# A change to a kernel

A Trainium2 kernel in raw Bass. Each change is traced through the code before it is run; then its result is given, and at the end why.

## The inputs

From the reference program:

~~~python
kernel_name = 'mk_sandwich_d1_jaxref_r8_345f2d'
~~~

The reference program's inputs, by name, type and shape:

~~~text
L0_attn_x: float32 [4, 256, 256]
L0_attn_norm_w: float32 [256]
L0_attn_in_proj_w: float32 [1024, 256]
L0_attn_conv_w: float32 [512, 1, 4]
L0_attn_conv_b: float32 [512]
L0_attn_x_proj_w: float32 [33, 512]
L0_attn_dt_w: float32 [512, 1]
L0_attn_dt_b: float32 [512]
L0_attn_A_log: float32 [512, 16]
L0_attn_D_param: float32 [512]
L0_attn_out_proj_w: float32 [256, 512]
L0_ffn_router_weight: float32 [32, 256]
L0_ffn_e_bias: float32 [32]
L0_ffn_Wg: float32 [32, 176, 256]
L0_ffn_Wu: float32 [32, 176, 256]
L0_ffn_Wd: float32 [32, 256, 176]
L0_ffn_sWg: float32 [352, 256]
L0_ffn_sWu: float32 [352, 256]
L0_ffn_sWd: float32 [256, 352]
~~~

## The kernel

This version passes the check below. Parts that the changes do not touch are left out, as marked.

~~~python
import math
from contextlib import ExitStack
import concourse.bass as bass
import numpy as np
from concourse import mybir
ALU = mybir.AluOpType
ACT = mybir.ActivationFunctionType
AX = mybir.AxisListType
F32 = mybir.dt.float32
F32R = mybir.dt.float32r
BF16 = mybir.dt.bfloat16
P = 128
BATCH, SEQ, D = 4, 256, 256
TOK = BATCH * SEQ
NT = TOK // P
HALF = 512
NH = TOK // HALF
TPH = NT // NH
KD = D // P
DI = 512
NQ = DI // P
NS = 16
KC = 4
NX = 2 * NS + 1
EPS = 1e-5
E, I, SI = 32, 176, 352
NG, TKG, TOPK = 8, 4, 8
GE = E // NG
SCALE = 2.5
NBS = (SI + P - 1) // P
NBE = E * I // P
assert NBE * P == E * I
NB = NBS + NBE
WB = 2 * KD * P + D
RING = 3
assert NBS == RING
LEAD = NH * NBS
TAIL = NB % RING
assert TAIL == 2
GROUP = math.gcd(I, P)
GPE, GPB = I // GROUP, P // GROUP
GATE_BANK, UP_BANK = (4, 7), (5, 6)
ROUTER_BANK = UP_BANK[1]
SUM_PLACE = [(0, 0), (0, D), (2, 0), (2, D), (4, 0), (5, 0), (6, 0), (7, 0)]
LOGIT_BANK = (ROUTER_BANK, 1)
IN_ORDER = (0, 1, 2, 4, 3, 5, 6, 7)
IN_SLOT = (2, 3, 0, 2, 1, 0, 3, 2)
QUARTER = TOK // 4
WARM0, WARM1, WARM2, WARM3 = 6, 8, 5, 6
MARK, NO_SCORE = -3.0e38, 3.0e38
OFF_NW = 0
OFF_CONV = OFF_NW + KD
OFF_CB = OFF_CONV + NQ * KC
OFF_XP = OFF_CB + NQ
OFF_DTW = OFF_XP + NQ * NX
OFF_DTB = OFF_DTW + NQ
OFF_AL = OFF_DTB + NQ
OFF_DP = OFF_AL + NQ * NS
OFF_RW = OFF_DP + NQ
NPAR = OFF_RW + KD * E
def experts_of(block):
    lo, hi = block * P, (block + 1) * P
    return [(e, max(e * I, lo) - lo, min((e + 1) * I, hi) - lo) for e in range(lo // I, (hi - 1) // I + 1)]
def build(nc, x, w_in, params, w_out, e_bias, w_moe, ident_d, sel_row_d, sel_c_d, out):
    with ExitStack() as ctx:
        def sb(name, shape, dt=F32):
            return ctx.enter_context(nc.sbuf_tensor(name, shape, dt))
        def sem(name):
            return ctx.enter_context(nc.semaphore(name))
        x_sb = sb("x_sb", [P, NT, D])
        x1 = sb("x1", [P, NT, D])
        wout = sb("wout", [P, NQ, D])
        par = sb("par", [P, NPAR])
        idn = sb("idn", [P, P])
        eb = sb("eb", [P, E])
        stats = sb("stats", [P, NT, 6])
        mv = sb("mv", [P, NT, 2])
        sd = sb("sd", [P, NT])
        rstd = sb("rstd", [P, NT])
        dv = sb("dv", [P, NT, 2])
        sdv = sb("sdv", [P, NT, 2])
        rdv = sb("rdv", [P, NT, 2])
        a_sb = sb("a_sb", [P, NQ * NS])
        xc = sb("xc", [P, NQ, TOK])
        sz = sb("sz", [P, NQ, TOK])
        ddiag = sb("ddiag", [P, NQ, P])
        selrow = sb("selrow", [NX, P])
        selc = sb("selc", [3 * 2 * NS, NS, P], BF16)
        with ExitStack() as early:
            def sbe(name, shape, dt=F32):
                return early.enter_context(nc.sbuf_tensor(name, shape, dt))
            xn = sbe("xn", [P, NT, D])
# ... lines 93 to 100 left out
        with ExitStack() as scanning:
            def sbs(name, shape, dt=F32):
                return scanning.enter_context(nc.sbuf_tensor(name, shape, dt))
# ... lines 104 to 114 left out
            with ExitStack() as splitting:
                cmid = splitting.enter_context(nc.sbuf_tensor("cmid", [2 * NS, TOK], BF16))
                cres = splitting.enter_context(nc.sbuf_tensor("cres", [2 * NS, 2, TOK], F32))
# ... lines 118 to 122 left out
        xn2 = sb("xn2", [P, NT, D])
        x2 = sb("x2", [P, NT, D])
# ... lines 125 to 137 left out
        ps = ctx.enter_context(nc.psum_tensor("ps", [P, 8, HALF], F32))
        def pair(k):
            return ps[:, 2 * k:2 * k + 2, :].rearrange("p a b -> p (a b)")
        cw_scratch = nc.dram_tensor("cw_scratch", [E * GPE, TOK], F32, kind="Internal").ap()
        cw_experts = nc.dram_tensor("cw_experts", [TPH, E, NH * P], F32, kind="Internal").ap()
        b_scratch = nc.dram_tensor("b_scratch", [NS, TOK], F32, kind="Internal").ap()
# ... lines 144 to 154 left out
        s_out = sem("out_stored")
# ... lines 156 to 212 left out
        s_sg = sem("silu_gate_ready")
        s_m1 = sem("gated_ready")
        s_h = sem("h_ready")
        s_hh = sem("h_high_ready")
        s_hl = sem("h_low_ready")
        s_wld = [sem(f"expert_weights_loaded{k}") for k in range(RING)]
        s_wh = sem("w_high_ready")
        s_wl = sem("w_low_ready")
        s_acc = sem("sums_copied")
        s_tp3 = sem("sums_transposed")
        s_var4 = sem("variance4_ready")
        s_sd4 = sem("deviation4_ready")
        s_fin = sem("final_ready")
        block = ctx.enter_context(nc.Block())
        @block.sync
        def _(sp):
            xt = x.rearrange("b s d -> (b s) d").rearrange("(t p) d -> p t d", p=P)
            def load_x(g):
                sp.dma_start(x_sb[:, g * TPH:(g + 1) * TPH, :], xt[:, g * TPH:(g + 1) * TPH, :]).then_inc(s_x[g], 16)
            def load_w_in(g):
                sp.dma_start(win[:, :, g * DI:(g + 1) * DI], w_in[:, :, g * DI:(g + 1) * DI]).then_inc(s_win[g], 16)
            load_x(0)
            sp.dma_start(idn[:], ident_d).then_inc(s_id, 16)
            sp.dma_start(par[:], params).then_inc(s_par, 16)
            load_x(1)
# ... lines 238 to 257 left out
            def load_weights(slot, b):
                sp.wait_ge(s_wl, b + (1 - RING))
                src = w_moe[bass.ds(b, 1), :, :].rearrange("p a w -> p (a w)") if in_loop(b) else w_moe[b]
                sp.dma_start(wraw[:, slot, :], src).then_inc(s_wld[slot], 16)
            def load_cw(slot, b):
                groups = bass.ds(GPB * b + -GPB * NBS, GPB) if in_loop(b) else slice(GPB * (b - NBS), GPB * (b - NBS + 1))
                src = cw_scratch[groups, :].rearrange("g (a t) -> g a t", a=1).to_broadcast([GPB, GROUP, TOK])
                sp.dma_start(cwrow[:, slot, :], src).then_inc(s_cwl[slot], 16)
# ... lines 266 to 270 left out
            for b in range(NBS, NBS + RING):
                for e, lo, hi in experts_of(b - NBS):
                    src = cw_experts[:, e, :].rearrange("t (a c) -> a t c", a=1).to_broadcast([hi - lo, TPH, NH * P])
                    sp.dma_start(cwrow[lo:hi, b % RING, :], src).then_inc(s_cwl[b % RING], 16)
            cw_out = cw_scratch.rearrange("(e k) (t c) -> t e k c", k=GPE, t=TPH)
            for t in range(TPH):
                src = cwT[t * E:(t + 1) * E, :, :].rearrange("e (a h) p -> e a (h p)", a=1).to_broadcast([E, GPE, NH * P])
                sp.dma_start(cw_out[t], src).then_inc(s_cwg, 16)
            sp.wait_ge(s_cwg, 16 * TPH)
            with sp.Fori(2, NB // RING) as m:
                for s in range(RING):
                    load_weights(s, RING * m + s)
                    sp.wait_ge(s_h, 2 * RING * m + 2 * (s + 1 - RING))
                    load_cw(s, RING * m + s)
            for b in range(NB - TAIL, NB):
                load_weights(b % RING, b)
                sp.wait_ge(s_h, 2 * (b + 1 - RING))
                load_cw(b % RING, b)
            ot = out.rearrange("b s d -> (b s) d").rearrange("(t p) d -> p t d", p=P)
            for g in range(NH):
                sp.wait_ge(s_fin, TPH * (g + 1))
                sp.dma_start(ot[:, g * TPH:(g + 1) * TPH, :], xn2[:, g * TPH:(g + 1) * TPH, :]).then_inc(s_out, 16)
            sp.wait_ge(s_out, 16 * NH)
        @block.tensor
        def _(pe):
            def keep_warm(n, bank, moving, cols):
                for _ in range(n):
                    nc.tensor.matmul(ps[:, bank, 0:cols], idn[:], moving, start=True, stop=True)
            pe.wait_ge(s_id, 16)
            keep_warm(WARM0, 7, idn[:], P)
            for g in range(NH):
                if g:
                    keep_warm(WARM1, 7, idn[:], P)
                for t in range(g * TPH, (g + 1) * TPH):
                    pe.wait_ge(s_xn, t + 1)
# ... lines 306 to 310 left out
            def in_proj(j):
                slot = IN_SLOT[j]
                rows = slice(j * P, (j + 1) * P)
                for h in range(NH):
                    if j == 0:
                        pe.wait_ge(s_xnl, KD * (h + 1))
# ... lines 317 to 322 left out
            def x_proj(j):
                pe.wait_ge(s_xc, j + 1)
                for h in range(NH):
                    mm = nc.tensor.matmul(ps[0:NX, 2 + h, :], par[:, OFF_XP + j * NX:OFF_XP + (j + 1) * NX],
                                          xc[:, j, h * HALF:(h + 1) * HALF], start=(j == 0), stop=(j == NQ - 1))
                mm.then_inc(s_xp, 1)
# ... lines 329 to 350 left out
            def c_bcast(n, wait):
                pe.wait_ge(*wait)
                for h in range(NH):
                    lhs = selc[:, n, :] if not in_loop(n) else selc[:, bass.ds(n, 1), :].rearrange("p a b -> p (a b)")
                    mm = nc.tensor.matmul(ps[:, 4 + h, :], lhs, c3[:, h * HALF:(h + 1) * HALF], start=True, stop=True)
                mm.then_inc(s_cb, 1)
            def y_skip(q, piece):
                cols = bass.ds(piece * QUARTER, QUARTER) if in_loop(piece) else slice(piece * QUARTER, (piece + 1) * QUARTER)
                nc.tensor.matmul(pair(3)[:, cols], ddiag[:, q, :], xc[:, q, cols], start=False, stop=False,
                                 skip_group_check=True)
            def y_add(slot, wait, first=False, last=False):
                pe.wait_ge(*wait)
                for h in range(NH):
                    mm = nc.tensor.matmul(ps[:, 6 + h, :], idn[:], hs[:, slot, h * HALF:(h + 1) * HALF],
                                          start=first, stop=last, skip_group_check=True)
                mm.then_inc(s_y, 1)
# ... lines 367 to 387 left out
            def out_proj(t, blocks):
                for q in blocks:
                    mm = nc.tensor.matmul(ps[:, t, 0:D], sz[:, q, t * P:(t + 1) * P], wout[:, q, :],
                                          start=(q == 0), stop=(q == NQ - 1))
                return mm
            def y_add_half(h):
                pe.wait_ge(s_hc, NS * NQ + h)
                nc.tensor.matmul(ps[:, 6 + h, :], idn[:], hs[:, 3, h * HALF:(h + 1) * HALF], start=False, stop=True,
                                 skip_group_check=True).then_inc(s_y, 1)
# ... lines 397 to 410 left out
            def transpose_xf(g):
                for t in range(g * TPH, (g + 1) * TPH):
                    pe.wait_ge(s_xf, t + 1)
                    for k in range(KD):
                        mm = nc.tensor.transpose(ps[:, 2 * k + g, (t % TPH) * P:(t % TPH + 1) * P],
                                                 xn2[:, t, k * P:(k + 1) * P], idn[:])
                mm.then_inc(s_tp2, 1)
            def logits(h):
                pe.wait_ge(s_xl, KD * (h + 1))
                pe.wait_ge(s_rwl, 1)
                cols = slice(h * HALF, (h + 1) * HALF)
                for k in range(KD):
                    for n, (w, r) in enumerate(((rwh, xfh), (rwh, xfl), (rwl, xfh))):
                        mm = nc.tensor.matmul(ps[0:E, LOGIT_BANK[h], :], w[:, k, :], r[:, k, cols],
                                              start=(k == 0 and n == 0), stop=(k == KD - 1 and n == 2))
                mm.then_inc(s_lg, 1)
            def transpose_scores():
                pe.wait_ge(s_sc, NH)
                for t in range(NT):
                    mm = nc.tensor.transpose(ps[:, ROUTER_BANK, t * E:(t + 1) * E], scoresT[:, t * P:(t + 1) * P],
                                             idn[0:E, 0:E])
                mm.then_inc(s_scT, 1)
            def transpose_combine():
                pe.wait_ge(s_cmb, 1)
                for h in range(NH):
                    mm = nc.tensor.transpose(ps[:, ROUTER_BANK, h * P:(h + 1) * P], rt[:, 0, h * P:(h + 1) * P], idn[:])
                mm.then_inc(s_cT, 1)
            def three(dst, w_cols, rhs_h, rhs_l, slot, start, stop):
                for n, (w, r) in enumerate(((wh, rhs_h), (wh, rhs_l), (wl, rhs_h))):
                    mm = nc.tensor.matmul(dst, w[:, slot, w_cols], r, start=(start and n == 0), stop=(stop and n == 2),
                                          skip_group_check=True)
                return mm
            def gate_up(half, par2, slot, b, step, up_bank, up_wait, first=False):
                cols = slice(half * HALF, (half + 1) * HALF)
                pe.wait_ge(s_wl, b + 1)
                if not first:
                    pe.wait_ge(s_sg, step - 1)
                for k in range(KD):
                    mm = three(ps[:, GATE_BANK[par2], :], slice(k * P, (k + 1) * P), xfh[:, k, cols], xfl[:, k, cols],
                               slot, k == 0, k == KD - 1)
                mm.then_inc(s_g, 1)
                if up_wait is not None:
                    pe.wait_ge(*up_wait)
                for k in range(KD):
                    mm = three(ps[:, up_bank, :], slice((KD + k) * P, (KD + k + 1) * P), xfh[:, k, cols],
                               xfl[:, k, cols], slot, k == 0, k == KD - 1)
                mm.then_inc(s_u, 1)
            def routed_gate_up(half, slot, b, step):
                gate_up(half, half, slot, b, step, UP_BANK[half], (s_h, step - 1))
            def down(half, par2, slot, steps, first, last):
                pe.wait_ge(s_hl, steps)
                for dblk in range(KD):
                    mm = three(ps[:, 2 * dblk + half, :], slice(2 * KD * P + dblk * P, 2 * KD * P + (dblk + 1) * P),
                               hh[:, par2, :], hl[:, par2, :], slot, first, last)
                mm.then_inc(s_d, 1)
            def shared_down(i):
                down(i // NBS, i % 2, i % NBS, i + 1, i % NBS == 0, False)
            transpose_xf(0)
            keep_warm(WARM3, 1, idn[:], P)
            pe.wait_ge(s_xl, KD)
            for i in range(LEAD):
                if i == NBS:
                    logits(1)
                    shared_down(i - 1)
                    transpose_scores()
                gate_up(i // NBS, i % 2, i % NBS, i % NBS, i, UP_BANK[0], (s_h, i) if i else None, i < 2)
                if i == 0:
                    logits(0)
                if i == NBS - 1:
                    transpose_xf(1)
                if i and i != NBS:
                    shared_down(i - 1)
            transpose_combine()
            gate_up(0, 0, 0, NBS, LEAD, UP_BANK[0], (s_h, LEAD))
            pe.wait_ge(s_cwT, 1)
            with pe.Fori(1, NB // RING) as m:
                for i in range(2 * RING):
                    prev, nxt = (i - 1) % (2 * RING), i + 1
                    down(prev % 2, prev % 2, prev // 2, 2 * RING * m + i, False, False)
                    routed_gate_up(nxt % 2, nxt // 2 % RING, RING * m + nxt // 2, 2 * RING * m + nxt)
            def transpose_sums(h):
                pe.wait_ge(s_acc, KD * (h + 1))
                for t in range(h * TPH, (h + 1) * TPH):
                    bank, col = SUM_PLACE[t]
                    for k in range(KD):
                        mm = nc.tensor.transpose(ps[:, bank, col + k * P:col + (k + 1) * P],
                                                 xc[:, k, t * P:(t + 1) * P], idn[:])
                    mm.then_inc(s_tp3, 1)
            first_step = 2 * (NB - TAIL)
            down(1, 1, (NB - TAIL - 1) % RING, first_step, False, False)
            for i in range(1, 2 * TAIL):
                b = NB - TAIL + i % TAIL
                gate_up(i // TAIL, i % 2, b % RING, b, first_step + i, UP_BANK[i % 2], (s_h, first_step + i - 1))
                down((i - 1) // TAIL, (i - 1) % 2, (NB - TAIL + (i - 1) % TAIL) % RING, first_step + i, False,
                     (i - 1) % TAIL == TAIL - 1)
            transpose_sums(0)
            down(1, 1, (NB - 1) % RING, 2 * NB, False, True)
            transpose_sums(1)
        @block.scalar
        def _(act):
            def deviations_x(g):
                ts = slice(g * TPH, (g + 1) * TPH)
                act.wait_ge(s_var, g + 1)
                nc.scalar.activation(sdv[:, ts, :], dv[:, ts, :], ACT.Sqrt).then_inc(s_sd, 1)
            def w_in_high(g):
                act.wait_ge(s_win[g], 16)
                nc.scalar.copy(winh[:, :, g * DI:(g + 1) * DI], win[:, :, g * DI:(g + 1) * DI]).then_inc(s_winh, 1)
            def xn_high(g):
                act.wait_ge(s_tp, g + 1)
                for k in range(KD):
                    nc.scalar.activation(xnh[:, k, g * HALF:(g + 1) * HALF], ps[:, 2 * g + k, :], ACT.Copy,
                                         scale=par[:, OFF_NW + k:OFF_NW + k + 1]).then_inc(s_xnh, 1)
            deviations_x(0)
            w_in_high(0)
# ... lines 525 to 529 left out
            def first_tap(j):
                slot = IN_SLOT[j]
                act.wait_ge(s_inp, IN_ORDER.index(j) + 1)
                if j >= 2:
                    act.wait_ge(s_xc, j - 1)
                nc.scalar.activation(cacc[:, j % 2, :], pair(slot), ACT.Identity,
                                     scale=par[:, OFF_CONV + j * KC + KC - 1:OFF_CONV + j * KC + KC],
                                     bias=par[:, OFF_CB + j:OFF_CB + j + 1]).then_inc(s_tap, 1)
            def silu_xc(j):
                act.wait_ge(s_conv, j + 1)
                nc.scalar.activation(xc[:, j, :], cacc[:, j % 2, :], ACT.Silu).then_inc(s_xc, 1)
            def silu_z(j):
                act.wait_ge(s_inp, IN_ORDER.index(NQ + j) + 1)
                nc.scalar.activation(sz[:, j, :], pair(IN_SLOT[NQ + j]), ACT.Silu).then_inc(s_z, 1)
            def softplus(q, steps=range(5)):
# ... lines 545 to 547 left out
                if 0 in steps:
                    if q:
                        act.wait_ge(s_dt, q)
                    nc.scalar.activation(sp_abs[:], row, ACT.Abs, scale=sc, bias=bi).then_inc(act_sp, 1)
                if 1 in steps:
                    act.wait_ge(act_sp, n + 1)
                    nc.scalar.activation(sp_exp[:], sp_abs[:], ACT.Exp, scale=-1.0).then_inc(act_sp, 1)
                if 2 in steps:
                    act.wait_ge(act_sp, n + 2)
                    nc.scalar.activation(sp_w[:], sp_exp[:], ACT.Identity, bias=1.0).then_inc(act_sp, 1)
                if 3 in steps:
                    nc.scalar.activation(sp_relu[:], row, ACT.Relu, scale=sc, bias=bi).then_inc(act_sp, 1)
                if 4 in steps:
                    act.wait_ge(act_sp, n + 3)
# ... lines 562 to 582 left out
            def decay(q, n, slot, wait):
                act.wait_ge(*wait)
                dst = pair(slot).rearrange("p (b s) -> p b s", b=BATCH)[:, :, 1:SEQ]
                src = dt[:, q % 2, :].rearrange("p (b s) -> p b s", b=BATCH)[:, :, 1:SEQ]
                sc = a_sb[:, bass.ds(n + NS * q, 1)] if in_loop(n) else a_sb[:, NS * q + n:NS * q + n + 1]
                nc.scalar.activation(dst, src, ACT.Exp, scale=sc).then_inc(s_da, 1)
            act.wait_ge(s_zero, 1)
            act.wait_ge(s_a, 1)
            act.wait_ge(s_xdt, 1)
            for q in range(NQ):
                act.wait_ge(s_dt, q + 1)
                for k in range(4):
                    u = NS * q + k
                    decay(q, k, k % 2, (s_scan, u - 1) if u >= 2 else (s_zero, 1))
                    if k and q + 1 < NQ:
                        softplus(q + 1, ((), (0,), (1, 2), (3, 4))[k])
# ... lines 599 to 601 left out
            def w_high(slot, wait_load, wait_down):
                act.wait_ge(s_wld[slot], wait_load)
                if wait_down is not None:
                    act.wait_ge(s_d, wait_down)
                nc.scalar.copy(wh[:, slot, :], wraw[:, slot, :]).then_inc(s_wh, 1)
            def deviation(g, s_v, s_dev):
                ts = slice(g * TPH, (g + 1) * TPH)
                act.wait_ge(s_v, g + 1)
                nc.scalar.activation(sd[:, ts], mv[:, ts, 1], ACT.Sqrt).then_inc(s_dev, 1)
            def x_high(g):
                act.wait_ge(s_tp2, g + 1)
                for k in range(KD):
                    nc.scalar.copy(xfh[:, k, g * HALF:(g + 1) * HALF], ps[:, 2 * k + g, :]).then_inc(s_xh, 1)
            def silu_gate(par2, step, first=False):
                act.wait_ge(s_g, step + 1)
                if not first:
                    act.wait_ge(s_h, step - 1)
                nc.scalar.activation(sg[:, par2, :], ps[:, GATE_BANK[par2], :], ACT.Silu).then_inc(s_sg, 1)
            def h_high(par2, step, first=False):
                act.wait_ge(s_h, step + 1)
                if not first:
                    act.wait_ge(s_d, step - 1)
                nc.scalar.copy(hh[:, par2, :], hbuf[:, par2, :]).then_inc(s_hh, 1)
            for b in range(NBS):
                w_high(b, 16, None)
            nc.scalar.copy(rwh[:], par[:, OFF_RW:OFF_RW + KD * E].rearrange("p (k e) -> p k e", k=KD)).then_inc(s_rwh, 1)
            deviation(0, s_var2, s_sd2)
            deviation(0, s_var3, s_sd3)
            x_high(0)
            deviation(1, s_var2, s_sd2)
            for i in range(LEAD):
                if i == 1:
                    deviation(1, s_var3, s_sd3)
                silu_gate(i % 2, i, i < 2)
                if i == LEAD - 1:
                    w_high(0, 32, NBS + 1)
                if i == NBS - 1:
                    x_high(1)
                h_high(i % 2, i, i < 2)
                if i == NBS - 1:
                    for h in range(NH):
                        act.wait_ge(s_lg, h + 1)
                        nc.scalar.activation(scoresT[:, h * HALF:(h + 1) * HALF], ps[0:E, LOGIT_BANK[h], :],
                                             ACT.Sigmoid).then_inc(s_sc, 1)
            act.wait_ge(s_cT, 1)
            nc.scalar.copy(cwT[:], ps[:, ROUTER_BANK, 0:NH * P].rearrange("p (h t) -> p h t", h=NH)).then_inc(s_cwT, 1)
            with act.Fori(1, NB // RING) as m:
                for s in range(RING):
                    silu_gate(0, 2 * RING * m + 2 * s)
                    h_high(0, 2 * RING * m + 2 * s)
                    if s + 1 < RING:
                        w_high(s + 1, 16 * m + 16, 2 * RING * m + (2 * (s + 1) - 3))
                    else:
                        w_high(0, 16 * m + 32, 2 * RING * m + (2 * RING - 3))
                    silu_gate(1, 2 * RING * m + (2 * s + 1))
                    h_high(1, 2 * RING * m + (2 * s + 1))
            w_high((NB - 1) % RING, 16 * ((NB - 1) // RING + 1), 2 * (NB - 1) - 3)
            for i in range(2 * TAIL):
                silu_gate(i % 2, 2 * (NB - TAIL) + i)
                h_high(i % 2, 2 * (NB - TAIL) + i)
                if i == TAIL:
                    act.wait_ge(s_d, 2 * NB - TAIL)
                    for k in range(KD):
                        nc.scalar.copy(xc[:, k, 0:HALF], ps[:, 2 * k, :]).then_inc(s_acc, 1)
            deviation(0, s_var4, s_sd4)
            act.wait_ge(s_d, 2 * NB)
            for k in range(KD):
                nc.scalar.copy(xc[:, k, HALF:TOK], ps[:, 2 * k + 1, :]).then_inc(s_acc, 1)
            deviation(1, s_var4, s_sd4)
        @block.gpsimd
        def _(pool):
            for g in range(2):
                rows = slice(g * DI, (g + 1) * DI)
                pool.wait_ge(s_winh, g + 1)
                nc.gpsimd.tensor_tensor(winl[:, :, rows], win[:, :, rows], winh[:, :, rows].bitcast(F32),
                                        ALU.subtract).then_inc(s_winl, 1)
            for t in range(NT):
                pool.wait_ge(s_xn, t + 1)
                nc.gpsimd.tensor_scalar(x1[:, t, :], x_sb[:, t, :], mv[:, t, 0:1], rdv[:, t, 0:1], ALU.subtract,
                                        ALU.mult).then_inc(s_x1, 1)
            def make_dtu(q):
                pool.wait_ge(s_dt, q + 1)
                if q >= 2:
                    pool.wait_ge(s_dbu, NS * (q - 1) - 1)
                nc.gpsimd.tensor_tensor(dtu[:, q % 2, :], dt[:, q % 2, :], xc[:, q, :], ALU.mult).then_inc(s_dtu, 1)
            def dbu_unit(q, n, slot, wait):
                if wait is not None:
                    pool.wait_ge(*wait)
                src = bbc[:, bass.ds(n, 1), :].rearrange("p a b -> p (a b)") if in_loop(n) else bbc[:, n, :]
                nc.gpsimd.tensor_tensor(dbu[:, slot, :], dtu[:, q % 2, :], src, ALU.mult).then_inc(s_dbu, 1)
            for q in range(NQ):
                pool.wait_ge(s_dtu, q + 1)
                if q == 0:
                    pool.wait_ge(s_bbc, 16)
                for k in range(q == 0, 4):
                    u = NS * q + k
                    dbu_unit(q, k, k, (s_scan, u - 3) if u >= 4 else None)
                with pool.Fori(1, 4) as j:
                    if q == 0:
                        pool.wait_ge(s_bbc, 16 * j + 16)
                    for k in range(4):
                        dbu_unit(q, 4 * j + k, k, (s_scan, 4 * j + (NS * q + k - 3)))
                if q + 1 < NQ:
                    make_dtu(q + 1)
            def w_low_pool(slot, b):
                pool.wait_ge(s_wh, b + 1)
                nc.gpsimd.tensor_tensor(wl[:, slot, :], wraw[:, slot, :], wh[:, slot, :].bitcast(F32),
                                        ALU.subtract).then_inc(s_wl, 1)
            for b in range(NBS):
                w_low_pool(b, b)
            pool.wait_ge(s_rwh, 1)
            nc.gpsimd.tensor_tensor(rwl[:], par[:, OFF_RW:OFF_RW + KD * E].rearrange("p (k e) -> p k e", k=KD),
                                    rwh[:].bitcast(F32), ALU.subtract).then_inc(s_rwl, 1)
            def low(par2, step, first):
                pool.wait_ge(s_hh, step + 1)
                if not first:
                    pool.wait_ge(s_d, step - 1)
                nc.gpsimd.tensor_tensor(hl[:, par2, :], hbuf[:, par2, :], hh[:, par2, :].bitcast(F32),
                                        ALU.subtract).then_inc(s_hl, 1)
            for i in range(LEAD):
                if i == LEAD - 1:
                    w_low_pool(0, NBS)
                low(i % 2, i, i < 2)
            with pool.Fori(1, NB // RING) as m:
                for i in range(2 * RING):
                    low(i % 2, 2 * RING * m + i, False)
            for i in range(2 * (NB - TAIL), 2 * NB):
                low(i % 2, i, False)
        @block.vector
        def _(dve):
            count = [0]
            def after(ins):
                count[0] += 1
                ins.then_inc(dve_step, 1)
                dve.wait_ge(dve_step, count[0])
            def moments(src, g, s_ready):
                for t in range(g * TPH, (g + 1) * TPH):
                    last = nc.vector.bn_stats(stats[:, t, :], src(t))
                after(last)
                for t in range(g * TPH, (g + 1) * TPH):
                    last = nc.vector.bn_aggr(mv[:, t, :], stats[:, t, :])
                after(last)
                ts = slice(g * TPH, (g + 1) * TPH)
                nc.vector.tensor_scalar(mv[:, ts, 1], mv[:, ts, 1], EPS, None, ALU.add).then_inc(s_ready, 1)
            def inverse(g, s_dev):
                ts = slice(g * TPH, (g + 1) * TPH)
                dve.wait_ge(s_dev, g + 1)
                after(nc.vector.reciprocal(rstd[:, ts], sd[:, ts]))
            def normed(dst, src, t):
                return nc.vector.tensor_scalar(dst, src, mv[:, t, 0:1], rstd[:, t:t + 1], ALU.subtract, ALU.mult)
            def both_norms(g):
                ts = slice(g * TPH, (g + 1) * TPH)
                dve.wait_ge(s_x[g], 16)
                for t in range(g * TPH, (g + 1) * TPH):
                    last = nc.vector.bn_stats(stats[:, t, :], x_sb[:, t, :])
                after(last)
                for t in range(g * TPH, (g + 1) * TPH):
                    last = nc.vector.bn_aggr(mv[:, t, :], stats[:, t, :])
                after(last)
                after(nc.vector.tensor_scalar(dv[:, ts, 0], mv[:, ts, 1], EPS, None, ALU.add))
                nc.vector.scalar_tensor_tensor(out=dv[:, ts, 1], in0=dv[:, ts, 0], scalar=EPS, in1=mv[:, ts, 1],
                                               op0=ALU.mult, op1=ALU.add).then_inc(s_var, 1)
                dve.wait_ge(s_sd, g + 1)
                after(nc.vector.reciprocal(rdv[:, ts, :], sdv[:, ts, :]))
                for t in range(g * TPH, (g + 1) * TPH):
                    nc.vector.tensor_scalar(xn[:, t, :], x_sb[:, t, :], mv[:, t, 0:1], rdv[:, t, 1:2], ALU.subtract,
                                            ALU.mult).then_inc(s_xn, 1)
            def xn_low(g):
                dve.wait_ge(s_par, 16)
                for k in range(KD):
                    cols, nw = slice(g * HALF, (g + 1) * HALF), par[:, OFF_NW + k:OFF_NW + k + 1]
                    dve.wait_ge(s_xnh, KD * g + k + 1)
                    nc.vector.scalar_tensor_tensor(out=xnl[:, k, cols], in0=ps[:, 2 * g + k, :], scalar=nw,
                                                   in1=xnh[:, k, cols].bitcast(F32), op0=ALU.mult,
                                                   op1=ALU.subtract).then_inc(s_xnl, 1)
# ... lines 777 to 796 left out
            dve.wait_ge(s_ea, 1)
            nc.vector.tensor_scalar(a_sb[:], a_sb[:], -1.0, None, ALU.mult).then_inc(s_a, 1)
            after(nc.vector.tensor_copy(c3[0:2 * NS, :], xs[0:2 * NS, :]))
            after(nc.vector.tensor_tensor(cres[:, 0, :], xs[0:2 * NS, :], c3[0:2 * NS, :], ALU.subtract))
# ... lines 801 to 804 left out
            def correction(q):
                dve.wait_ge(act_sp, 5 * q + 3)
                nc.vector.scalar_tensor_tensor(out=sp_exp[:], in0=sp_w[:], scalar=1.0, in1=sp_exp[:],
                                               op0=ALU.subtract, op1=ALU.subtract).then_inc(s_cor, 1)
            def corrected(q):
                dve.wait_ge(act_sp, 5 * q + 4)
                dve.wait_ge(s_cor, 2 * q + 1)
                nc.vector.tensor_tensor(sp_relu[:], sp_relu[:], sp_exp[:], ALU.subtract).then_inc(s_cor, 1)
            def make_dt(q):
                dve.wait_ge(act_sp, 5 * q + 5)
                dve.wait_ge(s_cor, 2 * q + 2)
                if q >= 2:
                    dve.wait_ge(s_da, NS * (q - 1))
                    dve.wait_ge(s_dtu, q - 1)
                nc.vector.tensor_tensor(dt[:, q % 2, :], sp_relu[:], sp_abs[:], ALU.add).then_inc(s_dt, 1)
            def scan(slot2, slot4, u, wait_y):
                dve.wait_ge(s_da, u + 1)
                first = not wait_y and u == 0
                dve.wait_ge(s_dbu0 if first else s_dbu, 1 if first else u)
                if wait_y:
                    dve.wait_ge(s_y, u - 3)
                nc.vector.tensor_tensor_scan(hs[:, slot4, :], pair(slot2), dbu[:, slot4, :], 0.0,
                                             ALU.mult, ALU.add).then_inc(s_scan, 1)
            def times_c(slot4, u1):
                dve.wait_ge(s_scan, u1)
                dve.wait_ge(s_cb, u1)
                nc.vector.tensor_tensor(hs[:, slot4, :], hs[:, slot4, :], pair(2), ALU.mult).then_inc(s_hc, 1)
            def gate_y(q):
                dve.wait_ge(s_y, NS * (q + 1))
                nc.vector.tensor_tensor(sz[:, q, :], pair(3), sz[:, q, :], ALU.mult).then_inc(s_yz, 1)
            correction(0)
            corrected(0)
            make_dt(0)
            dve.wait_ge(s_dt, 1)
            nc.vector.tensor_tensor(dtu[:, 0, :], dt[:, 0, :], xc[:, 0, :], ALU.mult).then_inc(s_dtu, 1)
            dve.wait_ge(s_z, 2)
            dve.wait_ge(s_xdt, 1)
            nc.vector.memset(ps[:, 0:4, :].rearrange("p a (b s) -> p (a b) s", s=SEQ)[:, :, 0:1], 0.0).then_inc(s_zero, 1)
            dve.wait_ge(s_bbc, 16)
            dve.wait_ge(s_dtu, 1)
            nc.vector.tensor_tensor(dbu[:, 0, :], dtu[:, 0, :], bbc[:, 0, :], ALU.mult).then_inc(s_dbu0, 1)
            dve.wait_ge(s_c3, 1)
            for q in range(NQ):
# ... lines 848 to 863 left out
            for h in range(NH):
                cols = slice(h * HALF, (h + 1) * HALF)
                dve.wait_ge(s_scan, NS * NQ)
                dve.wait_ge(s_cb, NS * NQ)
                nc.vector.tensor_tensor(hs[:, 3, cols], hs[:, 3, cols], ps[:, 4 + h, :], ALU.mult).then_inc(s_hc, 1)
            def gate_last(h):
                cols = slice(h * HALF, (h + 1) * HALF)
                dve.wait_ge(s_y, NS * NQ + h)
                nc.vector.tensor_tensor(sz[:, NQ - 1, cols], ps[:, 6 + h, :], sz[:, NQ - 1, cols],
                                        ALU.mult).then_inc(s_yz, 1)
            gate_last(0)
            def resid(t):
                dve.wait_ge(s_o, t + 1)
                return nc.vector.tensor_tensor(x1[:, t, :], ps[:, t, 0:D], x1[:, t, :], ALU.add)
            def aggregate(g, s_ready):
                for t in range(g * TPH, (g + 1) * TPH):
                    last = nc.vector.bn_aggr(mv[:, t, :], stats[:, t, :])
                after(last)
                ts = slice(g * TPH, (g + 1) * TPH)
                nc.vector.tensor_scalar(mv[:, ts, 1], mv[:, ts, 1], EPS, None, ALU.add).then_inc(s_ready, 1)
            def norm_sum(g):
                inverse(g, s_sd2)
                for t in range(g * TPH, (g + 1) * TPH):
                    last = normed(x1[:, t, :], x1[:, t, :], t)
                return last
            def norm_x2(g):
                inverse(g, s_sd3)
                for t in range(g * TPH, (g + 1) * TPH):
                    normed(xn2[:, t, :], x2[:, t, :], t).then_inc(s_xf, 1)
            def make_x2(g):
                for t in range(g * TPH, (g + 1) * TPH):
                    last = nc.vector.tensor_tensor(x2[:, t, :], x_sb[:, t, :], x1[:, t, :], ALU.add)
                return last
            def x_low(g):
                for k in range(KD):
                    cols = slice(g * HALF, (g + 1) * HALF)
                    dve.wait_ge(s_xh, KD * g + k + 1)
                    nc.vector.tensor_tensor(xfl[:, k, cols], ps[:, 2 * k + g, :], xfh[:, k, cols].bitcast(F32),
                                            ALU.subtract).then_inc(s_xl, 1)
            def w_low(slot, wait_high):
                dve.wait_ge(s_wh, wait_high)
                nc.vector.tensor_tensor(wl[:, slot, :], wraw[:, slot, :], wh[:, slot, :].bitcast(F32),
                                        ALU.subtract).then_inc(s_wl, 1)
            def shared_step(par2, step):
                dve.wait_ge(s_sg, step + 1)
                dve.wait_ge(s_u, step + 1)
                if step >= 2:
                    dve.wait_ge(s_hl, step - 1)
                nc.vector.tensor_tensor(hbuf[:, par2, :], ps[:, UP_BANK[0], :], sg[:, par2, :], ALU.mult).then_inc(s_h, 1)
            dve.wait_ge(s_x1, NT)
            for t in range(TPH):
                after(resid(t))
                last = nc.vector.bn_stats(stats[:, t, :], x1[:, t, :])
            after(last)
            aggregate(0, s_var2)
            gate_last(1)
            after(norm_sum(0))
            after(make_x2(0))
            moments(lambda t: x2[:, t, :], 0, s_var3)
            norm_x2(0)
            for t in range(TPH, NT):
                last = resid(t)
            x_low(0)
            after(last)
            moments(lambda t: x1[:, t, :], 1, s_var2)
            after(norm_sum(1))
            shared_step(0, 0)
            after(make_x2(1))
            moments(lambda t: x2[:, t, :], 1, s_var3)
            norm_x2(1)
            shared_step(1, 1)
            shared_step(0, 2)
            x_low(1)
            def r3(a):
                return a.rearrange("p (t e) -> p t e", t=NT)
            def r4(a):
                return a.rearrange("p (t g e) -> p t g e", t=NT, g=NG)
            scores = ps[:, ROUTER_BANK, 0:NT * E]
            dve.wait_ge(s_wout, 32)
            dve.wait_ge(s_scT, 1)
            ebb = eb[:].rearrange("p (a e) -> p a e", a=1).to_broadcast([P, NT, E])
            after(nc.vector.tensor_tensor(r3(sfc), r3(scores), ebb, ALU.add))
            W = NT * NG
            def v(slot, part):
                return rt[:, slot, part * W:(part + 1) * W].rearrange("p (t g) -> p t g", t=NT)
            def pairs(part):
                return rt[:, 1, 2 * part * W:2 * (part + 1) * W].rearrange("p (t g e) -> p t g e", t=NT, g=NG)
            even, odd = r4(sfc)[:, :, :, 0:GE:2], r4(sfc)[:, :, :, 1:GE:2]
            nc.vector.tensor_tensor(pairs(0), even, odd, ALU.max)
            after(nc.vector.tensor_tensor(pairs(1), even, odd, ALU.min))
            nc.vector.tensor_tensor(v(2, 0), pairs(0)[:, :, :, 0], pairs(0)[:, :, :, 1], ALU.max)
            nc.vector.tensor_tensor(v(2, 1), pairs(0)[:, :, :, 0], pairs(0)[:, :, :, 1], ALU.min)
            after(nc.vector.tensor_tensor(v(2, 2), pairs(1)[:, :, :, 0], pairs(1)[:, :, :, 1], ALU.max))
            after(nc.vector.tensor_tensor(v(2, 3), v(2, 1), v(2, 2), ALU.max))
            after(nc.vector.tensor_tensor(v(3, 0), v(2, 0), v(2, 3), ALU.add))
            shared_step(1, 3)
            for t in range(NT):
                last = nc.vector.max(rt[:, 5, t * NG:(t + 1) * NG], v(3, 0)[:, t, :])
            after(last)
            after(nc.vector.memset(rt[:, 5, 0:NT * NG].rearrange("p (t g) -> p t g", t=NT)[:, :, TKG:NG], NO_SCORE))
            for t in range(NT):
                last = nc.vector.match_replace(out=v(3, 1)[:, t, :], in_to_replace=rt[:, 5, t * NG:(t + 1) * NG],
                                               in_values=v(3, 0)[:, t, :], imm_value=MARK)
            after(last)
            after(nc.vector.tensor_scalar(v(2, 0), v(3, 1), MARK, None, ALU.is_equal))
            shared_step(0, 4)
            gm = rt[:, 2, 0:W].rearrange("p (t g e) -> p t g e", t=NT, e=1).to_broadcast([P, NT, NG, GE])
            after(nc.vector.tensor_tensor(r4(rt[:, 4, :]), r4(sfc), gm, ALU.mult))
            after(nc.vector.tensor_scalar(rt[:, 4, :], rt[:, 4, :], 0.0, None, ALU.add))
            for t in range(NT):
                last = nc.vector.max(rt[:, 5, t * TOPK:(t + 1) * TOPK], rt[:, 4, t * E:(t + 1) * E])
            after(last)
            for t in range(NT):
                last = nc.vector.match_replace(out=rt[:, 6, t * E:(t + 1) * E],
                                               in_to_replace=rt[:, 5, t * TOPK:(t + 1) * TOPK],
                                               in_values=rt[:, 4, t * E:(t + 1) * E], imm_value=MARK)
            after(last)
            shared_step(1, 5)
            after(nc.vector.scalar_tensor_tensor(out=rt[:, 7, :], in0=rt[:, 6, :], scalar=MARK, in1=scores,
                                                 op0=ALU.is_equal, op1=ALU.mult))
            after(nc.vector.tensor_reduce(rt[:, 5, 0:NT], r3(rt[:, 7, :]), AX.X, ALU.add))
            after(nc.vector.tensor_scalar(rt[:, 5, 0:NT], rt[:, 5, 0:NT], 1e-20, None, ALU.add))
            after(nc.vector.reciprocal(rt[:, 5, NT:2 * NT], rt[:, 5, 0:NT]))
            inv = rt[:, 5, NT:2 * NT].rearrange("p (t e) -> p t e", e=1).to_broadcast([P, NT, E])
            nc.vector.scalar_tensor_tensor(out=r3(rt[:, 0, :]), in0=r3(rt[:, 7, :]), scalar=SCALE, in1=inv,
                                           op0=ALU.mult, op1=ALU.mult).then_inc(s_cmb, 1)
            def extra(slot):
                return 16 * (len(experts_of(slot)) - 1)
            def routed_step(half, par2, slot, step, loads):
                dve.wait_ge(s_sg, step + 1)
                dve.wait_ge(s_cwl[slot], loads)
                dve.wait_ge(s_h, step - 1)
                weights = cwrow[:, slot, :].rearrange("p (t h c) -> p h t c", t=TPH, h=NH)[:, half, :, :]
                nc.vector.tensor_tensor(m1[:, par2, :].rearrange("p (t c) -> p t c", t=TPH), weights,
                                        sg[:, par2, :].rearrange("p (t c) -> p t c", t=TPH), ALU.mult).then_inc(s_m1, 1)
                dve.wait_ge(s_m1, step + (1 - LEAD))
                dve.wait_ge(s_u, step + 1)
                dve.wait_ge(s_hl, step - 1)
                nc.vector.tensor_tensor(hbuf[:, par2, :], ps[:, UP_BANK[par2], :], m1[:, par2, :], ALU.mult).then_inc(s_h, 1)
            with dve.Fori(1, NB // RING) as m:
                for s in range(RING):
                    routed_step(0, 0, s, 2 * RING * m + 2 * s, 16 * m + extra(s))
                    w_low((s + 1) % RING, RING * m + (s + 2))
                    routed_step(1, 1, s, 2 * RING * m + (2 * s + 1), 16 * m + extra(s))
            w_low((NB - 1) % RING, NB)
            for i in range(2 * TAIL):
                b = NB - TAIL + i % TAIL
                routed_step(i // TAIL, i % 2, b % RING, 2 * (NB - TAIL) + i, 16 * (b // RING) + extra(b % RING))
            def sums(t):
                bank, col = SUM_PLACE[t]
                return ps[:, bank, col:col + D]
            for g in range(NH):
                dve.wait_ge(s_tp3, TPH * (g + 1))
                moments(sums, g, s_var4)
                inverse(g, s_sd4)
                for t in range(g * TPH, (g + 1) * TPH):
                    last = normed(x1[:, t, :], sums(t), t)
                after(last)
                for t in range(g * TPH, (g + 1) * TPH):
                    nc.vector.tensor_tensor(xn2[:, t, :], x2[:, t, :], x1[:, t, :], ALU.add).then_inc(s_fin, 1)
def in_loop(n):
    return not isinstance(n, int)
def kernel(**inputs):
    import concourse.bacc as bacc
    import ml_dtypes
    from concourse.bass_utils import run_bass_kernel_spmd as run
    def a(name):
        return np.asarray(inputs["L0_" + name])
    def rows(m, n):
        return m.reshape(n, P, -1).transpose(1, 0, 2)
    params = np.concatenate([
        rows(a("attn_norm_w"), KD).reshape(P, -1),
        rows(a("attn_conv_w").reshape(DI, KC), NQ).reshape(P, -1),
        rows(a("attn_conv_b"), NQ).reshape(P, -1),
        rows(a("attn_x_proj_w").T, NQ).reshape(P, -1),
        rows(a("attn_dt_w"), NQ).reshape(P, -1),
        rows(a("attn_dt_b"), NQ).reshape(P, -1),
        rows(a("attn_A_log"), NQ).reshape(P, -1),
        rows(a("attn_D_param"), NQ).reshape(P, -1),
        rows(a("ffn_router_weight").T, KD).reshape(P, -1),
    ], axis=1)
    pad = np.zeros((NB * P - E * I - SI, D), np.float32)
    def blocks(routed, shared):
        return np.concatenate([shared, pad, routed]).reshape(NB, P, D)
    def stationary(w):
        return w.reshape(NB, P, KD, P).transpose(0, 3, 2, 1).reshape(NB, P, KD * P)
    gate = stationary(blocks(a("ffn_Wg").reshape(E * I, D), a("ffn_sWg")))
    up = stationary(blocks(a("ffn_Wu").reshape(E * I, D), a("ffn_sWu")))
    down = blocks(a("ffn_Wd").transpose(0, 2, 1).reshape(E * I, D), a("ffn_sWd").T)
    sel_row = np.zeros((NX, P), np.float32)
    sel_row[NX - 1] = 1
    sel_c = np.zeros((3, 2 * NS, NS, P), ml_dtypes.bfloat16)
    for n in range(NS):
        sel_c[:, NS + n, n] = 1
    arrays = {
        "x": a("attn_x"),
        "w_in": rows(a("attn_in_proj_w").T, KD),
        "params": params,
        "w_out": rows(a("attn_out_proj_w").T, NQ),
        "e_bias": a("ffn_e_bias"),
        "w_moe": np.concatenate([gate, up, down], axis=2),
        "ident": np.eye(P, dtype=np.float32),
        "sel_row": sel_row,
        "sel_c": sel_c.reshape(3 * 2 * NS, NS, P),
    }
    arrays = {n: np.ascontiguousarray(v) for n, v in arrays.items()}
    nc = bacc.Bacc("TRN2", target_bir_lowering=False, num_devices=1)
    aps = [nc.dram_tensor(n, v.shape, mybir.dt.from_np(v.dtype), kind="ExternalInput").ap() for n, v in arrays.items()]
    aps.append(nc.dram_tensor("out", (BATCH, SEQ, D), F32, kind="ExternalOutput").ap())
    build(nc, *aps)
    return run(nc, [arrays], core_ids=[0]).results[0]["out"]
~~~

## The check

Each version is built for the chip and then run in the instruction-level simulator with its race detector on. The run must end, and the outputs must be finite and agree with the reference within bounds. A version can fail by a data race, a semaphore race, a deadlock, NaN or inf, wrong values, a read of memory that it has not written, or a refusal by the build. The simulator fills memory that was never written with NaN and refuses most reads of bytes that still belong to an earlier tile.

## Change 1, to the kernel above

~~~diff
--- before.py
+++ after.py
@@ -77,6 +77,7 @@
         mv = sb("mv", [P, NT, 2])
         sd = sb("sd", [P, NT])
         rstd = sb("rstd", [P, NT])
+        nmr = sb("nmr", [P, NT])
         dv = sb("dv", [P, NT, 2])
         sdv = sb("sdv", [P, NT, 2])
         rdv = sb("rdv", [P, NT, 2])
@@ -222,7 +223,11 @@
         s_tp3 = sem("sums_transposed")
         s_var4 = sem("variance4_ready")
         s_sd4 = sem("deviation4_ready")
-        s_fin = sem("final_ready")
+        s_inv4 = sem("inverse4_ready")
+        s_n4 = sem("first_half_normed")
+        s_n5 = sem("last_tiles_normed")
+        s_fin0 = sem("first_half_ready")
+        s_fin = sem("second_half_ready")
         block = ctx.enter_context(nc.Block())
         @block.sync
         def _(sp):
@@ -287,10 +292,12 @@
                 sp.wait_ge(s_h, 2 * (b + 1 - RING))
                 load_cw(b % RING, b)
             ot = out.rearrange("b s d -> (b s) d").rearrange("(t p) d -> p t d", p=P)
-            for g in range(NH):
-                sp.wait_ge(s_fin, TPH * (g + 1))
-                sp.dma_start(ot[:, g * TPH:(g + 1) * TPH, :], xn2[:, g * TPH:(g + 1) * TPH, :]).then_inc(s_out, 16)
-            sp.wait_ge(s_out, 16 * NH)
+            sp.wait_ge(s_fin0, TPH)
+            sp.dma_start(ot[:, 0:TPH, :], xn2[:, 0:TPH, :]).then_inc(s_out, 16)
+            for t in range(TPH, NT, 2):
+                sp.wait_ge(s_fin, t + 2 - TPH)
+                sp.dma_start(ot[:, t:t + 2, :], xn2[:, t:t + 2, :]).then_inc(s_out, 16)
+            sp.wait_ge(s_out, 16 * (1 + TPH // 2))
         @block.tensor
         def _(pe):
             def keep_warm(n, bank, moving, cols):
@@ -478,9 +485,10 @@
                     logits(0)
                 if i == NBS - 1:
                     transpose_xf(1)
+                if i == LEAD - 1:
+                    transpose_combine()
                 if i and i != NBS:
                     shared_down(i - 1)
-            transpose_combine()
             gate_up(0, 0, 0, NBS, LEAD, UP_BANK[0], (s_h, LEAD))
             pe.wait_ge(s_cwT, 1)
             with pe.Fori(1, NB // RING) as m:
@@ -489,13 +497,14 @@
                     down(prev % 2, prev % 2, prev // 2, 2 * RING * m + i, False, False)
                     routed_gate_up(nxt % 2, nxt // 2 % RING, RING * m + nxt // 2, 2 * RING * m + nxt)
             def transpose_sums(h):
-                pe.wait_ge(s_acc, KD * (h + 1))
-                for t in range(h * TPH, (h + 1) * TPH):
-                    bank, col = SUM_PLACE[t]
-                    for k in range(KD):
+                for k in range(KD):
+                    pe.wait_ge(s_acc, KD if h == 0 else KD + k + 1)
+                    for t in range(h * TPH, (h + 1) * TPH):
+                        bank, col = SUM_PLACE[t]
                         mm = nc.tensor.transpose(ps[:, bank, col + k * P:col + (k + 1) * P],
                                                  xc[:, k, t * P:(t + 1) * P], idn[:])
-                    mm.then_inc(s_tp3, 1)
+                        if k == KD - 1:
+                            mm.then_inc(s_tp3, 1)
             first_step = 2 * (NB - TAIL)
             down(1, 1, (NB - TAIL - 1) % RING, first_step, False, False)
             for i in range(1, 2 * TAIL):
@@ -630,9 +639,9 @@
             x_high(0)
             deviation(1, s_var2, s_sd2)
             for i in range(LEAD):
+                silu_gate(i % 2, i, i < 2)
                 if i == 1:
                     deviation(1, s_var3, s_sd3)
-                silu_gate(i % 2, i, i < 2)
                 if i == LEAD - 1:
                     w_high(0, 32, NBS + 1)
                 if i == NBS - 1:
@@ -668,6 +677,11 @@
             for k in range(KD):
                 nc.scalar.copy(xc[:, k, HALF:TOK], ps[:, 2 * k + 1, :]).then_inc(s_acc, 1)
             deviation(1, s_var4, s_sd4)
+            act.wait_ge(s_inv4, 1)
+            for t in range(NT - 2, NT):
+                bank, col = SUM_PLACE[t]
+                nc.scalar.activation(x1[:, t, :], ps[:, bank, col:col + D], ACT.Identity, scale=rstd[:, t:t + 1],
+                                     bias=nmr[:, t:t + 1]).then_inc(s_n5, 1)
         @block.gpsimd
         def _(pool):
             for g in range(2):
@@ -727,6 +741,9 @@
                     low(i % 2, 2 * RING * m + i, False)
             for i in range(2 * (NB - TAIL), 2 * NB):
                 low(i % 2, i, False)
+            for t in range(TPH):
+                pool.wait_ge(s_n4, t + 1)
+                nc.gpsimd.tensor_tensor(xn2[:, t, :], x2[:, t, :], x1[:, t, :], ALU.add).then_inc(s_fin0, 1)
         @block.vector
         def _(dve):
             count = [0]
@@ -930,8 +947,8 @@
             shared_step(0, 0)
             after(make_x2(1))
             moments(lambda t: x2[:, t, :], 1, s_var3)
+            shared_step(1, 1)
             norm_x2(1)
-            shared_step(1, 1)
             shared_step(0, 2)
             x_low(1)
             def r3(a):
@@ -956,10 +973,10 @@
             after(nc.vector.tensor_tensor(v(2, 2), pairs(1)[:, :, :, 0], pairs(1)[:, :, :, 1], ALU.max))
             after(nc.vector.tensor_tensor(v(2, 3), v(2, 1), v(2, 2), ALU.max))
             after(nc.vector.tensor_tensor(v(3, 0), v(2, 0), v(2, 3), ALU.add))
-            shared_step(1, 3)
             for t in range(NT):
                 last = nc.vector.max(rt[:, 5, t * NG:(t + 1) * NG], v(3, 0)[:, t, :])
             after(last)
+            shared_step(1, 3)
             after(nc.vector.memset(rt[:, 5, 0:NT * NG].rearrange("p (t g) -> p t g", t=NT)[:, :, TKG:NG], NO_SCORE))
             for t in range(NT):
                 last = nc.vector.match_replace(out=v(3, 1)[:, t, :], in_to_replace=rt[:, 5, t * NG:(t + 1) * NG],
@@ -978,7 +995,6 @@
                                                in_to_replace=rt[:, 5, t * TOPK:(t + 1) * TOPK],
                                                in_values=rt[:, 4, t * E:(t + 1) * E], imm_value=MARK)
             after(last)
-            shared_step(1, 5)
             after(nc.vector.scalar_tensor_tensor(out=rt[:, 7, :], in0=rt[:, 6, :], scalar=MARK, in1=scores,
                                                  op0=ALU.is_equal, op1=ALU.mult))
             after(nc.vector.tensor_reduce(rt[:, 5, 0:NT], r3(rt[:, 7, :]), AX.X, ALU.add))
@@ -987,6 +1003,7 @@
             inv = rt[:, 5, NT:2 * NT].rearrange("p (t e) -> p t e", e=1).to_broadcast([P, NT, E])
             nc.vector.scalar_tensor_tensor(out=r3(rt[:, 0, :]), in0=r3(rt[:, 7, :]), scalar=SCALE, in1=inv,
                                            op0=ALU.mult, op1=ALU.mult).then_inc(s_cmb, 1)
+            shared_step(1, 5)
             def extra(slot):
                 return 16 * (len(experts_of(slot)) - 1)
             def routed_step(half, par2, slot, step, loads):
@@ -1012,15 +1029,27 @@
             def sums(t):
                 bank, col = SUM_PLACE[t]
                 return ps[:, bank, col:col + D]
-            for g in range(NH):
-                dve.wait_ge(s_tp3, TPH * (g + 1))
-                moments(sums, g, s_var4)
-                inverse(g, s_sd4)
+            def sum_moments(g):
                 for t in range(g * TPH, (g + 1) * TPH):
-                    last = normed(x1[:, t, :], sums(t), t)
+                    dve.wait_ge(s_tp3, t + 1)
+                    last = nc.vector.bn_stats(stats[:, t, :], sums(t))
                 after(last)
-                for t in range(g * TPH, (g + 1) * TPH):
-                    nc.vector.tensor_tensor(xn2[:, t, :], x2[:, t, :], x1[:, t, :], ALU.add).then_inc(s_fin, 1)
+                aggregate(g, s_var4)
+            sum_moments(0)
+            inverse(0, s_sd4)
+            for t in range(TPH):
+                normed(x1[:, t, :], sums(t), t).then_inc(s_n4, 1)
+            sum_moments(1)
+            inverse(1, s_sd4)
+            nc.vector.scalar_tensor_tensor(out=nmr[:, TPH:NT], in0=mv[:, TPH:NT, 0], scalar=-1.0, in1=rstd[:, TPH:NT],
+                                           op0=ALU.mult, op1=ALU.mult).then_inc(s_inv4, 1)
+            for t in range(TPH, NT - 2):
+                last = normed(x1[:, t, :], sums(t), t)
+            after(last)
+            for t in range(TPH, NT):
+                if t >= NT - 2:
+                    dve.wait_ge(s_n5, t - (NT - 3))
+                nc.vector.tensor_tensor(xn2[:, t, :], x2[:, t, :], x1[:, t, :], ALU.add).then_inc(s_fin, 1)
 def in_loop(n):
     return not isinstance(n, int)
 def kernel(**inputs):
~~~

### Trace

1. Hunks in order.
- `nmr` is added: [P, 8] fp32, 32 bytes per partition.
- Semaphores `s_inv4`, `s_n4`, `s_n5`, `s_fin0` are added, and `s_fin` now serves the second half.
- Sync stores tiles 0-3 on `s_fin0`, then tile pairs 4-5 and 6-7 on `s_fin`; the last wait is 48.
- `transpose_combine()` (bank 6) moves into LEAD trip 5, before `shared_down(4)`.
- `transpose_sums` becomes k-outer, with `s_acc` per k for h=1.
- ACT trip 1: `silu_gate` goes before `deviation(1, s_var3)`.
- ACT tail: tiles 6 and 7 are normalised into `x1`.
- Pool tail: adds tiles 0-3 into `xn2`.
- DVE: `shared_step` for steps 1, 3 and 5 moves.
- DVE tail: `sum_moments` with per-tile `s_tp3` waits, then the `nmr` computation and a split final add.

2. Space and new names. `nmr` is 32 bytes and the total cannot be formed from the printed lines. Its columns 4-7 are written by the `scalar_tensor_tensor` that raises `s_inv4`; ACT waits `s_inv4` 1 and reads columns 6 and 7 only. `rstd[:, 4:8]` is read by that instruction after the `after(...)` in `inverse(1, s_sd4)`. Written before read.

3. Stores. Is any count wrong? `s_fin0` reaches 4 from four Pool adds, and sync waits TPH=4. For t=4 the wait is `s_fin` 2; for t=6 it is 4. `s_out` gets 3 × 16 = 48 = `16 * (1 + TPH // 2)`. No intermediate value of `s_out` is waited on, so the shared completion semaphore is sound.

4. `transpose_combine` at PE i=5: can it deadlock? PE order is gate_up(5), `s_cmb` wait, shared_down(4). gate_up(5) needs `s_h` 5, given by DVE `shared_step(0, 4)`. DVE then runs to `s_cmb` without a cross-engine wait, since `shared_step(1, 5)` now follows it. Nothing DVE needs before `s_cmb` depends on shared_down(4): step 4 needs `s_sg` 5, `s_u` 5, `s_hl` 3, all from earlier trips. ACT at trip 5 needs `s_d` 4, raised by shared_down(3) in trip 4. `shared_step(1, 5)` then needs `s_u` 6, already issued by gate_up(5), and `s_hl` 4. No cycle.

5. Bank 6 around that move. The last read of `scores` is the DVE multiply guarded by `after(...)`, before `s_cmb`; the transposes come later. Between them and ACT's `cwT` copy, PE uses banks 0 and 2 or 1 and 3 (shared_down), then 4 and 5 (gate_up 6); it waits `s_cwT` before the loop, where bank 6 is next used. Ordered.

6. ACT trip 1 and DVE step 1. `silu_gate(1)` needs `s_g` 2; PE raises it after the gate matmuls of gate_up(1), before its `s_h` 1 wait. DVE `shared_step(1, 1)` needs `s_sg` 2 and `s_u` 2; the latter needs `s_h` 1 from step 0, already done. ACT then runs `deviation(1, s_var3)`: `s_var3` 2 precedes step 1 on DVE. `norm_x2(1)` follows with `s_sd3` 2. transpose_xf(1), after gate_up(2), receives `s_xf` 8; gate_up(2) needs `s_h` 2. No cycle. Step 3 moves across `max` on `rt` only, which it does not touch.

7. `transpose_sums` data order. For h=0, k=0 waits `s_acc` 2, so banks 0 and 2 are both copied out before any overwrite. For h=1, k=0 waits 3 and reads `xc[:, 0, 512:]`, whose copy raised 3; k=1 waits 4. Destinations 4-7 were last read by silu and DVE steps which `down(1, 1, ..., 2 * NB)` already waited on through `s_hl`. Data reads are correct. With MATMULs completing in program order, as the Trainium skill's TensorE page states, the k=1 increment covers k=0 of the same tile.

8. Per-tile waits against banks. The order for h=0 is k=0: tiles 0, 1, 2, 3; then k=1: tile 0 (`s_tp3` 1), tile 1 (2), tile 2 (3), tile 3 (4). `SUM_PLACE` gives tile 0 `(0, 0)` and tile 1 `(0, D)`: both are bank 0. Tiles 2 and 3 are both bank 2. DVE does `dve.wait_ge(s_tp3, t + 1)` and then `bn_stats(stats[:, t, :], sums(t))`. At t=0 it needs only value 1 and reads bank 0, columns 0-255, all partitions. PE's next instruction, tile 1 with k=1, writes bank 0, columns 384-511, all partitions. Does a line order them? PE has no wait between the two transposes, since `s_acc` is waited once per k. DVE does not wait for 2 until t=1. The removed `dve.wait_ge(s_tp3, TPH * (g + 1))` was what held all four transposes before the first read. So a TensorE write and a VectorE read of one bank and quadrant are unordered. The bytes are disjoint, but the Trainium skill's PSUM page says such a pair collides at disjoint columns too and must be guarded by bank × quadrant.

9. The same at t=2: DVE waits 3 and reads bank 2, columns 0-255, while tile 3 with k=1 writes bank 2, columns 384-511. A second occurrence. In the second half, tiles 4-7 sit in banks 4, 5, 6, 7, one each, so a read of bank 4 beside a write of bank 5 is clean.

10. Tail on ACT and DVE. ACT reads banks 6 and 7 after `s_inv4`, when DVE has finished all `bn_stats`; DVE reads banks 4 and 5 at that time. No shared bank. ACT writes `x1` tiles 6 and 7; DVE waits `s_n5` 1 and 2 before adding them. Tiles 4 and 5 are covered by `after(last)`. The ACT operands are [P, 1] fp32 scale and bias, legal.

11. Pool tail. It reads SBUF only: `x1` after `s_n4` t+1 and `x2`, written long before. `xn2` was last read by transpose_xf, which precedes `s_tp3` and hence `s_n4`. `deviation(0, s_var4)` needs only transpose_sums(0), which PE runs before the last `down`; no deadlock. Four adds touch separate tiles.

12. Weighing. Waits, counts, values and operands hold up. The remaining fault is bank 0 (then bank 2), read by `bn_stats` under `s_tp3` 1 (then 3) while the neighbouring tile's transpose may still be writing that bank. No line orders the pair on any schedule. The bytes do not overlap, so only a check by bank reports it, which leaves doubt. The forecast is a PSUM bank conflict.

Verdict before the run: it fails with a data race (chance of passing: 35 in 100).

### Result

The version failed with a data race.

~~~text
PsumBankConflict: PSUM bank conflict (core 0): DVE READ(ps) and the earlier PE WRITE(ps) both use PSUM bank 0, partitions 0-31, and nothing orders them: the earlier instruction is PE instruction #2189 and engine DVE is only synchronized with PE instructions through #2188.
Prior Instruction I-1268 :  PE Matmult out=[dt.float32@ps_set+384:[[4096, 128], [1, 128]]] in=[dt.float32@idn_set:[[128, 128], [1, 128]], dt.float32@xc_set+1152:[[4096, 128], [1, 128]]] start_tensor_calc=True stop_tensor_calc=True is_transpose=True tile_size=(128, 128) tile_position=(0, 0)  update:S[sums_transposed]++1
Current Instruction I-3048 : DVE BNStats wait:S[sums_transposed]>=1 out=[dt.float32@stats_set:[[48, 128], [1, 6]]] in=[dt.float32@ps_set:[[4096, 128], [1, 256]]] 
~~~

## Trying a fix

Step 8 found this: I-1268 (PE #2189) is tile 1's k=1 transpose at `ps+384`; I-3048 reads bank 0 with `s_tp3` 1, which covers only #2188. Step 9's bank 2 pair has the same slip. The first-half waits must cover both tiles of a bank, 2 and 4.

~~~diff
--- before.py
+++ after.py
@@ -1032,5 +1032,5 @@
             def sum_moments(g):
                 for t in range(g * TPH, (g + 1) * TPH):
-                    dve.wait_ge(s_tp3, t + 1)
+                    dve.wait_ge(s_tp3, t + 1 if g else t + 2 - t % 2)
                     last = nc.vector.bn_stats(stats[:, t, :], sums(t))
                 after(last)
~~~

Tiles 0 and 1 now wait for 2, tiles 2 and 3 for 4, so every transpose into the bank ends before its first `bn_stats`. PE reaches 4 without anything from the DVE tail, so no deadlock arises. Tiles 4-7 have a bank each and keep `t + 1`. No semaphore or space is added. What is left is a second fault behind the first, in the ACT or Pool tail, where the recounted orders hold. Chance of passing: 91 in 100.

The patched version passed the check.

The run confirms that waits of 2 and 4 order the transposes into banks 0 and 2 before `bn_stats`; the patched version was not run on a chip. The patch cures the fault. It gives up only the overlap of tile 0's or tile 2's read with its bank neighbour's last transpose. Per-tile waits for tiles 4 to 7 stay, and the printed code shows no further place to mend. No run tested the bank 2 wait alone.

## Why change 1 failed

The deciding rule is the Trainium skill's PSUM page: two engines are kept apart by bank × quadrant, and disjoint columns still collide. Before the change, `dve.wait_ge(s_tp3, TPH * (g + 1))` waited for 4 in the first half before `moments` read anything, so no transpose into banks 0 and 2 was left. On a chip the page says overlapping accesses raise `PSUM_COLLISION` and colliding reads mostly get wrong data; whether the two overlap in time here is not run.

The trace in hindsight. The forecast was right, and step 8 decided it. One miscount stands there: the old wait "held all four transposes", but a half has 4 × 2 = 8 transposes, with four increments. Step 9's second pair, in bank 2, follows from the same lines, though no message reports it; the patched version orders it too, with its wait of 4. The result settles step 12's doubt about disjoint bytes: the check goes by bank and partitions, whatever the columns. No deciding step rested on left-out lines.

To carry over. When one wait for a whole group is split into per-tile waits, look up which tiles share a PSUM bank: a read by VectorE or ScalarE and every TensorE write to that bank in the same quadrants must be ordered, by a wait on one side or the other, even at other columns.
